# A change to a kernel

A Trainium2 kernel in raw Bass. Each change is traced through the code before it is run; then its result is given, and at the end why.

## The inputs

The reference program's inputs, by name, type and shape:

~~~text
x: float32 [6250, 256]
src: int32 [200000]
dst: int32 [200000]
L0_gnn_w1: float32 [256, 256]
L0_gnn_b1: float32 [256]
L0_gnn_g1: float32 [256]
L0_gnn_bt1: float32 [256]
L0_gnn_wg: float32 [512, 512]
L0_gnn_bg: float32 [512]
L0_gnn_gg: float32 [512]
L0_gnn_btg: float32 [512]
L0_gnn_w2: float32 [256, 512]
L0_gnn_b2: float32 [256]
L0_gnn_g2: float32 [256]
L0_gnn_bt2: float32 [256]
L0_ffn_Wr: float32 [256, 8]
L0_ffn_br: float32 [8]
L0_ffn_W1: float32 [8, 256, 256]
L0_ffn_b1: float32 [8, 256]
L0_ffn_g1: float32 [8, 256]
L0_ffn_be1: float32 [8, 256]
L0_ffn_m1: float32 [8, 256]
L0_ffn_v1: float32 [8, 256]
L0_ffn_W2: float32 [8, 256, 256]
L0_ffn_b2: float32 [8, 256]
L0_ffn_g2: float32 [8, 256]
L0_ffn_be2: float32 [8, 256]
L0_ffn_m2: float32 [8, 256]
L0_ffn_v2: float32 [8, 256]
L0_ffn_Wo: float32 [8, 256, 256]
L0_ffn_bo: float32 [8, 256]
~~~

## The kernel

This version passes the check below. Parts that the changes do not touch are left out, as marked.

~~~python
from contextlib import ExitStack
import numpy as np
import concourse.bass as bass
from concourse import mybir
F32 = mybir.dt.float32
F32R = mybir.dt.float32r
BF16 = mybir.dt.bfloat16
I32 = mybir.dt.int32
ALU = mybir.AluOpType
ACT = mybir.ActivationFunctionType
AXX = mybir.AxisListType.X
P = 128
N = 6250
C = 256
KC = C // P
E = 200000
NE = 8
NT = -(-N // P)
TPC = 7
NCH = NT // TPC
CW = TPC * P
NP = NT * P
TAIL = N - (NT - 1) * P
CUT = 512
PIECES = ((0, CUT), (CUT, CW - CUT))
# ... lines 26 to 40 stand in the diff
SLOT = 32
KSTACK = 2 * SLOT + NE
# ... lines 43 to 49 stand in the diff
        self.base = -(-nc.sbuf_base // 64) * 64
        self.top = nc.sbuf_usable_end
    def region(self, *names_sizes):
        at, out = self.base, {}
        for name, size in names_sizes:
            out[name] = at
            at += -(-size // 64) * 64
            assert at <= self.top, (name, at, self.top)
        return out, at
    def at(self, name, shape, dtype, offset):
        return self.nc.alloc_sbuf_tensor_at(name, shape, dtype, offset=offset)
def build(nc, io):
    ctx = ExitStack()
    with ctx:
        plan = Plan(nc)
        def sem(name):
            return ctx.enter_context(nc.semaphore(name))
        gates = {}
        def wait(eng, s, value):
            eng.wait_ge(s, value)
            if not isinstance(value, int):
                eng.sem_inc(gates[eng.engine], 1)
        for e, nm in ((nc.tensor, "pe"), (nc.vector, "dve"), (nc.scalar, "act"), (nc.gpsimd, "pool"), (nc.sync, "sp")):
            gates[e.engine] = sem("gate_" + nm)
        ztab = nc.dram_tensor("ztab", (NP, C), F32, kind="Internal").ap()
        res_d = nc.dram_tensor("res_d", (NP, C), F32, kind="Internal").ap()
        runs = nc.dram_tensor("runs", (N + P * WIN, C), F32, kind="Internal").ap()
        wsp = nc.dram_tensor("wsp", (NE, P, 2 * EW), F32, kind="Internal").ap()
        MAT = KC * NP * 4
        small = [("ident", P * 4), ("vecs", 2048), ("stats", 4 * 2 * NCH * 6 * 4), ("fine", 2048),
                 ("pos", NT * 4), ("pos_stage", 64)]
        common, free0 = plan.region(*small)
        ident = plan.at("ident", [P, P], F32, common["ident"])
# ... lines 83 to 85 left out
        pos_i = plan.at("pos_i", [P, NT], I32, common["pos"])
        pos_stage = plan.at("pos_stage", [P, TPC], I32, common["pos_stage"])
        def sub(base, *names_sizes):
            at, out = base, {}
            for name, size in names_sizes:
                out[name] = at
                at += -(-size // 64) * 64
                assert at <= plan.top, (name, at, plan.top)
            return out
# ... lines 95 to 100 left out
        def vec(name, j=None):
            a, k = off[name]
            return vecs[:, a:a + k] if j is None else vecs[:, a + j:a + j + 1]
# ... lines 104 to 111 left out
        def dv(name, j=None):
            a, k = der[name]
            return vecs[:, a:a + k] if j is None else vecs[:, a + j:a + j + 1]
# ... lines 115 to 117 left out
        ps = ctx.enter_context(nc.psum_tensor("ps", [P, 8, 512], F32))
# ... lines 119 to 131 left out
        def three(pe, out, pairs, first, last):
            n = len(pairs)
            for i, ((wh, wl), (xh, xl)) in enumerate(pairs):
                pe.matmul(out, wh, xh, start=first and i == 0, stop=False)
                pe.matmul(out, wh, xl, start=False, stop=False)
                r = pe.matmul(out, wl, xh, start=False, stop=last and i == n - 1)
            return r
# ... lines 139 to 142 left out
        def windows(eng, tile, dram, s):
# ... lines 144 to 146 left out
            eng.dma_start(tile[P - 1:P, 0:LASTW], dram[(P - 1) * WIN:E].rearrange("(a w) -> a w", a=1)).then_inc(s, 16)
        def tile_of(arr, c, t):
            return arr[:, bass.ds(c * TPC + t, 1), :].rearrange("p a n -> p (a n)")
        def layer_stats(dve, arr, c, s_done):
# ... lines 151 to 156 left out
            dve.sem_inc(s_done, 1)
        def layer_apply(dve, out, arr, c):
            for t in range(TPC):
                r = dve.tensor_scalar(out[:, t, :], tile_of(arr, c, t), mv1[:, t, 0:1], rs1[:, t:t + 1], ALU.subtract, ALU.mult)
            return r
        def pairs(eng, body):
            with eng.Fori(0, (NCH - 3) // 2) as i:
                body(2 * i, 0, True)
                body(2 * i + 1, 1, True)
            body(NCH - 3, 0, True)
            body(NCH - 2, 1, False)
            body(NCH - 1, 0, False)
        def chunks(eng, body):
# ... lines 170 to 185 stand in the diff
        h0l = plan.at("h0l", [P, KC, CW], F32R, q["h0l"])
        zc = plan.at("zc", [P, KC, CW], F32, q["zc"])
        tabc = plan.at("tabc", [P, TPC, C], F32, q["tabc"])
# ... lines 189 to 201 stand in the diff
        stage = plan.at("stage", [P, NG, GRP], I32, p2["stage"])
        tri = plan.at("tri", [P, P], F32, p2["tri"])
        ones = plan.at("ones", [P, P], F32, p2["ones"])
        cnt = plan.at("cnt", [P, 6, NT], F32, p2["cnt"])
        zr = plan.at("zr", [P, P], BF16, p2["zr"])
# ... lines 207 to 215 stand in the diff
        s_zero, s_idn, s_wh, s_wl, s_sgn = sem("s_zero"), sem("s_idn"), sem("s_wh"), sem("s_wl"), sem("s_sgn")
        s_mv, s_sd, s_h0, s_T, s_hi, s_lo = sem("s_mv"), sem("s_sd"), sem("s_h0"), sem("s_T"), sem("s_hi"), sem("s_lo")
        s_Z, s_zc, s_TT, s_tab, s_zst = sem("s_Z"), sem("s_zc"), sem("s_TT"), sem("s_tab"), sem("s_zst")
        s_xr, s_tfree, s_store, s_late = sem("s_xr"), sem("s_tfree"), sem("s_store"), sem("s_late")
        s_bnd, s_src = sem("s_bnd"), sem("s_src")
        s_bnv, s_bsd = sem("s_bnv"), sem("s_bsd")
        mv1 = fine[:, 0:14].rearrange("p (t n) -> p t n", n=2)
        sd1, rs1, t1 = fine[:, 14:21], fine[:, 21:28], fine[:, 28:35]
# ... lines 224 to 226 left out
        def bn_vectors(dve, blocks, gamma, beta, a, c, s_var, s_sqrt, nth):
# ... lines 228 to 230 left out
            dve.sem_inc(s_var, 1)
# ... lines 232 to 239 left out
        def bn_sqrt(act, blocks, s_var, s_sqrt, nth):
            act.wait_ge(s_var, nth)
            act.activation(bsd[:, 0:blocks], bmv[:, 0:blocks, 1], ACT.Sqrt, bias=dv("eps")).then_inc(s_sqrt, 1)
        def rows(dram, c, last):
            return dram[bass.ds(c * CW, CW), :].rearrange("(t p) n -> p t n", p=P)
        with nc.Block() as block:
            @block.sync
            def _(sp):
                sp.dma_start(vecs[:, 0:nvec], io["vecs"]).then_inc(s_vec, 16)
                sp.dma_start(w1r[:], io["w1T"]).then_inc(s_w1, 16)
                def load(c):
                    sp.dma_start(x_all[:, bass.ds(c * TPC, TPC), :], rows(io["x"], c, False)).then_inc(s_x, 16)
                def store(c, last):
                    wait(sp, s_xr, c + 1)
                    sp.dma_start(rows(res_d, c, last), x_all[:, bass.ds(c * TPC, TPC), :]).then_inc(s_store, 16)
                    wait(sp, s_tab, c + 2)
                    sp.dma_start(rows(ztab, c, last), tabc[:]).then_inc(s_store, 16)
                    if not last:
                        sp.dma_start(rows(runs, c, last), tabc[:]).then_inc(s_store, 16)
                    else:
                        a = c * CW
                        sp.dma_start(runs[a:a + (TPC - 1) * P, :].rearrange("(t p) n -> p t n", p=P),
                                     tabc[:, 0:TPC - 1, :]).then_inc(s_late, 16)
                        sp.dma_start(runs[N - TAIL:N, :], tabc[0:TAIL, TPC - 1, :]).then_inc(s_late, 16)
                    wait(sp, s_store, 48 * c + (32 if last else 48))
                    sp.sem_inc(s_tfree, 1)
# ... lines 266 to 311 left out
            def _(act):
                act.sem_inc(s_tab, 1)
                act.wait_ge(s_w1, 16)
                act.activation(w1h[:], w1r[:], ACT.Copy).then_inc(s_wh, 1)
                act.wait_ge(s_sgn, 1)
                def root(c):
                    wait(act, s_mv, c + 1)
                    act.activation(sd1, mv1[:, :, 1], ACT.Sqrt, bias=dv("eps")).then_inc(s_sd, 1)
                def hi(c):
                    wait(act, s_T, c + 1)
                    act.activation(h0h[:], psk(), ACT.Copy).then_inc(s_hi, 1)
                def z_out(c):
                    wait(act, s_zst, c + 1)
                    for m in range(KC):
                        wait(act, s_Z, 2 * c + m + 1)
# ... lines 327 to 334 stand in the diff
                root(0)
                root(1)
                hi(0)
                with act.Fori(0, NCH - 2) as c:
# ... lines 339 to 348 left out
            def _(dve):
                dve.memset(x_all[96:P, NT - 1, :], 0.0).then_inc(s_zero, 1)
                dve.sem_inc(s_tfree, 1)
                dve.sem_inc(s_zst, 1)
# ... lines 353 to 432 left out
            def _(pe):
# ... lines 434 to 441 left out
                def mm(c):
                    wait(pe, s_lo, c + 1)
                    wait(pe, s_tab, c + 1)
                    for m in range(KC):
                        for b, (a, w) in enumerate(PIECES):
                            r = three(pe, ps[:, 4 + 2 * m + b, 0:w],
                                      [((w1h[:, k, m * P:(m + 1) * P], w1l[:, k, m * P:(m + 1) * P]),
                                        (h0h[:, k, a:a + w], h0l[:, k, a:a + w])) for k in range(KC)], True, True)
                        r.then_inc(s_Z, 1)
                def table(c):
                    wait(pe, s_zc, 2 * c + 2)
                    for t in range(TPC):
                        for m in range(KC):
                            r = pe.transpose(banks(4, 4)[:, t * C + m * P:t * C + (m + 1) * P], zc[:, m, t * P:(t + 1) * P], ident[:])
                    r.then_inc(s_TT, 1)
                turn(0)
                with pe.Fori(0, NCH - 1) as c:
                    mm(c)
                    turn(c + 1)
# ... lines 461 to 477 stand in the diff
        tailT = plan.at("tailT", [P, KC, P], F32, w["tailT"])
        scan = plan.at("scan", [P, KC, P], F32, w["scan"])
# ... lines 480 to 495 stand in the diff
            @block.gpsimd
# ... lines 497 to 554 stand in the diff
                with nc.allow_non_contiguous_dma(reason="127 single elements, once"):
                    sp.dma_start(rowi[0:1, 0:P - 1], bass.AP(io["dst"].tensor, WIN - 1, [[0, 1], [WIN, P - 1]])).then_inc(s_row, 16)
# ... lines 557 to 587 stand in the diff
                        if k % GRP == GRP - 1:
# ... lines 589 to 696 stand in the diff
            def _(dve):
                lastd, firstd = ps[:, 3, 0:P], ps[:, 3, P:2 * P]
                ends, start_pen, take_pen = rowx[:, 0, :], rowx[:, 1, :], rowx[:, 2, :]
# ... lines 700 to 719 left out
                dve.tensor_tensor(fix[:], ps[:, 5, 0:C], fix[:], ALU.max).then_inc(s_p2d, 1)
            @block.tensor
            def _(pe):
                for k in range(KC):
                    r = pe.transpose(ps[:, 4, k * P:(k + 1) * P], ring[:, STEPS - 1, k * P:(k + 1) * P], ident[:])
                r.then_inc(s_c5, 1)
                pe.wait_ge(s_c6, 1)
                for k in range(KC):
                    r = pe.transpose(ps[:, 5, k * P:(k + 1) * P], tailT[:, k, :], ident[:])
                r.then_inc(s_c7, 1)
            @block.gpsimd
            def _(pool):
                pool.indirect_dma_start(fix[:], None, runs, bass.IndirectOffsetOnAxis(ap=fixi[:], axis=0)).then_inc(s_fg, 16)
# ... lines 733 to 749 stand in the diff
        def paired(eng, step):
            step(0, 0, True, False)
            with eng.Fori(0, (NCH - 3) // 2) as k:
# ... lines 753 to 756 left out
        with nc.Block() as block:
            @block.sync
            def _(sp):
                sp.dma_start(wbr[:], io["wgT"][:, KC:2 * KC, :]).then_inc(s_wb, 16)
                sp.dma_start(w2r[:], io["w2T"]).then_inc(s_w2, 16)
# ... lines 762 to 764 left out
            def _(pool):
                def body(c, last):
                    wait(pool, s_px, c + 1)
                    for t in range(TPC):
                        pool.indirect_dma_start(gm[:, t, :], None, runs,
                                                bass.IndirectOffsetOnAxis(ap=pos_stage[:, t:t + 1], axis=0)).then_inc(s_gm[t], 16)
                chunks(pool, body)
            @block.scalar
            def _(act):
                act.activation(pos_stage[:], pos_i[:, 0:TPC], ACT.Copy).then_inc(s_px, 1)
# ... lines 775 to 797 left out
                        r = dve.scalar_tensor_tensor(out=ml[:, par, k, :], in0=psk()[:, k, :], scalar=dv("a1", k),
                                                     in1=mh[:, par, k, :].bitcast(F32), op0=ALU.mult, op1=ALU.subtract)
# ... lines 800 to 823 left out
            def _(pe):
# ... lines 825 to 830 left out
                def step(c, par, first, last):
                    wait(pe, s_ml, c + 1)
                    for m in range(GM):
                        wait(pe, s_gev, GM * c + m + 1)
                        cols = slice(m * P, (m + 1) * P)
                        for b, (a, w) in enumerate(PIECES):
                            r = three(pe, ps[:, 4 + 2 * (m % 2) + b, 0:w],
                                      [((wbh[:, k, cols], wbl[:, k, cols]), (mh[:, par, k, a:a + w], ml[:, par, k, a:a + w]))
                                       for k in range(KC)], True, True)
                        r.then_inc(s_G, 1)
                        if m == 1 and not last:
                            turn(c + 1)
# ... lines 843 to 853 stand in the diff
        s_u, s_up, s_uh, s_ul, s_O, s_oev = (sem("s4_" + k) for k in "u up uh ul O oev".split())
        with nc.Block() as block:
            @block.scalar
            def _(act):
                def body(c, last):
                    for j in range(2):
                        wait(act, s_ul, 2 * c + j + 1)
                        for k in range(GM):
                            r = act.activation(u[:, j, k, :], gT[:, k, bass.ds(c * CW + j * HW, HW)], ACT.Gelu_apprx_tanh,
                                               bias=dv("cg", k), scale=dv("ag", k))
# ... lines 864 to 866 left out
                        act.activation(uh[:, j, 0:2, :], u[:, j, 0:2, :], ACT.Copy).then_inc(s_uh, 1)
# ... lines 868 to 870 left out
            def _(pool):
                def body(c, last):
                    for j in range(2):
                        wait(pool, s_u, 2 * c + j + 1)
                        wait(pool, s_O, 2 * c + j + 1)
                        pool.tensor_copy(uh[:, j, 2:GM, :], u[:, j, 2:GM, :]).then_inc(s_up, 1)
# ... lines 877 to 907 left out
            def _(pe):
                pe.sem_inc(s_O, 2)
                def body(c, last):
                    for j in range(2):
                        wait(pe, s_ul, 2 * c + j + 3)
                        wait(pe, s_oev, 2 * c + j + 1)
                        for m in range(KC):
                            cols = slice(m * P, (m + 1) * P)
# ... lines 916 to 946 left out
        s_wr, s_z, s_v, s_V, s_x1, s_mv2, s_sd2, s_hn, s_N, s_nh, s_nl, s_L, s_lg, s_LT, s_lc, s_sub, s_exp, s_w = (
            sem("s5_" + k) for k in "wr z v V x1 mv2 sd2 hn N nh nl L lg LT lc sub exp w".split())
        s_sh, s_sl, s_wT, s_wTs, s_B, s_y0, s_wrh, s_wrl, s_bos, s_bol, s_bo, s_fsd, s_fs = (
            sem("s5_" + k) for k in "sh sl wT wTs B y0 wrh wrl bos bol bo fsd fs".split())
        s_mm, s_ev, s_hl6, s_acc, s_l3, s_outx = (sem("s6_" + k) for k in "mm ev hl acc l3 outx".split())
# ... lines 952 to 958 stand in the diff
        def cols67(n):
            return banks(6, 2)[:, 0:n]
        def w3(c):
            return wv[:, c % 2, :].rearrange("p (t n) -> p t n", n=NE)
        with nc.Block() as block:
            @block.sync
            def _(sp):
                def residual(c):
                    sp.dma_start(y[:, c % 3, :, :], rows(res_d, c, False)).then_inc(s_res[c % 3], 16)
                def weights(n):
                    sp.dma_start(fw[:, n % 3, :, :, :, :].rearrange("p a j k n -> p (a j k n)").bitcast(F32), wsp[n % NE]).then_inc(s_fw[n % 3], 16)
# ... lines 970 to 1007 left out
            def _(act):
# ... lines 1009 to 1017 left out
                def norm_hi(c, h):
                    t0, t1 = BHALF[h]
# ... lines 1020 to 1086 left out
            def _(dve):
                def x_one(c, h):
                    t0, t1 = BHALF[h]
# ... lines 1090 to 1111 left out
                def norm_lo(c, h):
                    t0, t1 = BHALF[h]
# ... lines 1114 to 1136 left out
                def bias_in(c, h):
                    t0, t1 = BHALF[h]
# ... lines 1139 to 1220 left out
            def _(pe):
                def turn_v(c, h):
# ... lines 1223 to 1228 left out
                    t0, t1 = BHALF[h]
# ... lines 1230 to 1234 left out
                def turn_n(c, h):
# ... lines 1236 to 1241 left out
                    t0, t1 = BHALF[h]
# ... lines 1243 to 1269 left out
                def bias(c, h):
# ... lines 1271 to 1276 left out
                    t0, t1 = BHALF[h]
# ... lines 1278 to 1280 left out
                def layer(n, j, m, src_h, src_l):
                    cols = slice(m * P, (m + 1) * P)
# ... lines 1283 to 1348 left out
def kernel(**inputs):
# ... lines 1350 to 1352 left out
    def cols(v):
# ... lines 1354 to 1361 left out
    data = {
        "x": a["x"], "src": a["src"], "dst": a["dst"],
        "vecs": np.concatenate([cols(named[n]) for n, _ in VECS], axis=1),
        "w1T": blocks(a[g + "w1"].T), "wgT": blocks(a[g + "wg"].T), "w2T": blocks(a[g + "w2"].T),
        "Wr": blocks(a[f + "Wr"]), "br": a[f + "br"].reshape(NE, 1), "bo": a[f + "bo"],
        "Wx": np.stack([np.concatenate([blocks(a[f + k][e]).reshape(P, KC * C) for k in ("W1", "W2", "Wo")], axis=1) for e in range(NE)]),
# ... lines 1368 to 1374 left out
~~~

## The check

Each version is built for the chip and then run in the instruction-level simulator with its race detector on. The run must end, and the outputs must be finite and agree with the reference within bounds. A version can fail by a data race, a semaphore race, a deadlock, NaN or inf, wrong values, a read of memory that it has not written, or a refusal by the build. The simulator fills memory that was never written with NaN and refuses most reads of bytes that still belong to an earlier tile. The race detector takes semaphore waits and drains, with what follows from them, as order. Queue order serves between TensorE's matmuls and transposes, except in the row-tile case below; on another engine it does not order a compute instruction's write after an earlier compute instruction's read, whatever the distance. It also counts as data races, when nothing orders them, two engines on one PSUM bank and 32-partition quadrant, reads included; two matmuls from different row tiles of one tiling mode into one bank and quadrant; and two Pool instructions in which different Q7 cores both read or both write the same 16 partitions, the cores being counted from each operand's start partition. A wait on an engine's compute instruction covers its earlier compute instructions. Most reads of SBUF or PSUM bytes last written under another tensor's name are refused, padding included.

## Change 1, to the kernel above

~~~diff
--- before.py
+++ after.py
@@ -26,15 +26,18 @@
 LASTP = ((0, CUT), (CUT, CW - CUT - (NP - N)))
 HW = CW // 2
 GRP = 6
-NG = 3
+NG = 9
 STEPS = GRP * NG
-ROUNDS = 87
+ROUNDS = 29
 WIN = ROUNDS * STEPS
 GM = 4
 LASTW = E - (P - 1) * WIN
-HCOL = 27
-HGRP = HCOL // NG
-HROUNDS = WIN // HCOL
+HROUNDS = 27
+HCOL = WIN // HROUNDS
+HBLK = (7, 7, 7, 7, 6, 6, 6, 6, 6)
+HAT = tuple(sum(HBLK[:g]) for g in range(NG))
+HBIG = max(HBLK)
+HFIRST = HROUNDS - 2 * NCH
 EPS = 1e-5
 BN_EPS = 0.001
 NEG = -1.0e37
@@ -43,7 +46,7 @@
 FAR = 8191
 EW = 3 * KC * C
 STEPN = NE * (NT // TPC)
-assert NCH * TPC == NT and WIN * P >= E and HROUNDS * HCOL == WIN and HROUNDS < ROUNDS
+assert NCH * TPC == NT and WIN * P >= E and HROUNDS * HCOL == WIN and sum(HBLK) == HCOL and NE < HFIRST and HROUNDS < ROUNDS
 class Plan:
     def __init__(self, nc):
         self.nc = nc
@@ -170,16 +173,14 @@
             with eng.Fori(0, NCH - 1) as c:
                 body(c, False)
             body(NCH - 1, True)
-        places = sub(free0, ("zT", MAT), ("gT", 2 * MAT), ("ring", STEPS * C * 4), ("src", WIN * 4), ("pen", WIN * 4),
-                     ("free", 0))
-        zT = plan.at("zT", [P, KC, NP], F32, places["zT"])
+        places = sub(free0, ("ring", STEPS * C * 4), ("gT", 2 * MAT), ("src", WIN * 4), ("pen", WIN * 4), ("free", 0))
         gT = plan.at("gT", [P, GM, NP], F32, places["gT"])
         ring = plan.at("ring", [P, STEPS, C], F32, places["ring"])
         src_i = plan.at("src_i", [P, WIN], I32, places["src"])
         pen = plan.at("pen", [P, WIN], F32, places["pen"])
         q = sub(places["gT"], ("x", NT * C * 4), ("h0c", TPC * C * 4), ("h0h", KC * CW * 4), ("h0l", KC * CW * 4),
                 ("zc", KC * CW * 4), ("tabc", TPC * C * 4), ("w1", KC * C * 4), ("w1h", KC * C * 4), ("w1l", KC * C * 4))
-        assert q["w1l"] + KC * C * 4 <= places["ring"]
+        assert q["w1l"] + KC * C * 4 <= places["src"]
         x_all = plan.at("x_all", [P, NT, C], F32, q["x"])
         h0c = plan.at("h0c", [P, TPC, C], F32, q["h0c"])
         h0h = plan.at("h0h", [P, KC, CW], F32R, q["h0h"])
@@ -189,13 +190,14 @@
         w1r = plan.at("w1r", [P, KC, C], F32, q["w1"])
         w1h = plan.at("w1h", [P, KC, C], F32R, q["w1h"])
         w1l = plan.at("w1l", [P, KC, C], F32R, q["w1l"])
-        p2 = sub(places["free"], ("lo16", WIN * 2), ("hi16", WIN * 2), ("oh_lo", NG * HGRP * P * 2), ("oh_hi", NG * HGRP * NT * 2),
+        p2 = sub(places["free"], ("lo16", WIN * 2), ("hi16", WIN * 2), ("oh_lo", HBIG * P * 2), ("oh_hi", HBIG * NT * 2),
                 ("iota", P * 4), ("io_lo", P * 2), ("io_hi", NT * 2 + 2), ("stage", NG * GRP * 4), ("tri", P * 4),
-                ("ones", P * 4), ("cnt", 6 * NT * 4), ("zr", P * 2), ("rowi", 2 * P * 4), ("rowf", 2 * P * 4), ("node", NT * 4), ("fixi", 64))
+                ("ones", P * 4), ("cnt", 6 * NT * 4), ("zr", P * 2), ("rowi", 2 * P * 4), ("rowf", 2 * P * 4), ("node", NT * 4), ("fixi", 64),
+                ("wah", KC * 512 * 4), ("wal", KC * 512 * 4), ("hh", KC * 512 * 4), ("hx", KC * 512 * 4), ("zrow", 4 * C * 4))
         lo16 = plan.at("lo16", [P, WIN], BF16, p2["lo16"])
         hi16 = plan.at("hi16", [P, WIN], BF16, p2["hi16"])
-        oh_lo = plan.at("oh_lo", [P, NG, HGRP, P], BF16, p2["oh_lo"])
-        oh_hi = plan.at("oh_hi", [P, NG, HGRP, NT], BF16, p2["oh_hi"])
+        oh_lo = plan.at("oh_lo", [P, HBIG, P], BF16, p2["oh_lo"])
+        oh_hi = plan.at("oh_hi", [P, HBIG, NT], BF16, p2["oh_hi"])
         iota = plan.at("iota_i", [P, P], I32, p2["iota"])
         io_lo = plan.at("io_lo", [P, P], BF16, p2["io_lo"])
         io_hi = plan.at("io_hi", [P, NT], BF16, p2["io_hi"])
@@ -207,9 +209,9 @@
         rowi = plan.at("rowi", [1, 2 * P], I32, p2["rowi"])
         rowf = plan.at("rowf", [1, 2 * P], F32, p2["rowf"])
         node_i = plan.at("node_i", [P, NT], I32, p2["node"])
-        dst_i = plan.at("dst_i", [P, WIN], I32, p2["oh_lo"])
+        dst_i = plan.at("dst_i", [P, WIN], I32, p2["wah"])
         dig_i = plan.at("dig_i", [P, WIN], I32, places["ring"])
-        assert WIN * 4 <= NG * HGRP * P * 2
+        assert WIN * 4 <= 2 * KC * 512 * 4 and WIN * 4 <= STEPS * C * 4
         first_len = fine[:, 500:501]
         dst0 = fine[:, 501:502]
         s_x, s_xt, s_vec, s_w1, s_dst = sem("s_x"), sem("s_xt"), sem("s_vec"), sem("s_w1"), sem("s_dst")
@@ -327,8 +329,6 @@
                         act.activation(zc[:, m, :], banks(4 + 2 * m, 2)[:, 0:CW], ACT.Identity,
                                        bias=dv("sb1", m), scale=dv("sgn", m)).then_inc(s_zc, 1)
                 def keep(c):
-                    act.drain()
-                    act.activation(zT[:, :, bass.ds(c * CW, CW)], zc[:], ACT.Copy)
                     wait(act, s_TT, c + 1)
                     wait(act, s_tfree, c + 1)
                     act.activation(tabc[:].rearrange("p t n -> p (t n)"), banks(4, 4)[:, 0:TPC * C], ACT.Copy).then_inc(s_tab, 1)
@@ -461,17 +461,17 @@
                     table(c)
                 mm(NCH - 1)
                 table(NCH - 1)
-        w = sub(places["free"], ("wgh", KC * 512 * 4), ("wgl", KC * 512 * 4), ("hh", KC * HW * 4), ("hl", KC * HW * 4))
-        assert w["hl"] + KC * HW * 4 <= p2["iota"]
-        wah = plan.at("wah", [P, KC, 512], F32R, w["wgh"])
-        wal = plan.at("wal", [P, KC, 512], F32R, w["wgl"])
-        hh = plan.at("hh", [P, KC, HW], F32R, w["hh"])
-        hl = plan.at("hl", [P, KC, HW], F32R, w["hl"])
-        w = sub(places["gT"], ("wg", KC * 512 * 4), ("wgb", KC * 512 * 4), ("xr", NE * EW * 4), ("xh", 2 * EW * 4), ("xl", 2 * EW * 4))
-        assert w["xl"] + 2 * EW * 4 <= places["ring"]
+        wah = plan.at("wah", [P, KC, 512], F32R, p2["wah"])
+        wal = plan.at("wal", [P, KC, 512], F32R, p2["wal"])
+        hh = plan.at("hh", [P, KC, 512], F32R, p2["hh"])
+        hx = plan.at("hx", [P, KC, 512], F32, p2["hx"])
+        hl = plan.at("hl", [P, KC, 512], F32R, p2["hx"])
+        zrow = plan.at("zrow", [P, 4, C], F32, p2["zrow"])
+        w = sub(places["gT"], ("wg", KC * 512 * 4), ("wgb", KC * 512 * 4), ("xr", NE * EW * 4), ("xh", EW * 4), ("xl", EW * 4))
+        assert w["xl"] + EW * 4 <= places["src"]
         xr = plan.at("xr", [P, NE, EW], F32, w["xr"])
-        xh = plan.at("xh", [P, 2, EW], F32R, w["xh"])
-        xl = plan.at("xl", [P, 2, EW], F32, w["xl"])
+        xh = plan.at("xh", [P, EW], F32R, w["xh"])
+        xl = plan.at("xl", [P, EW], F32, w["xl"])
         war = plan.at("war", [P, KC, 512], F32, w["wg"])
         wbq = plan.at("wbq", [P, KC, 512], F32, w["wgb"])
         w = sub(places["free"], ("tailT", KC * P * 4), ("scan", KC * P * 4), ("fix", C * 4), ("rowx", 3 * P * 4))
@@ -480,16 +480,14 @@
         fix = plan.at("fix", [P, C], F32, w["fix"])
         rowx = plan.at("rowx", [P, 3, P], F32, w["rowx"])
         fixi = plan.at("fixi", [P, 1], I32, p2["fixi"])
-        s_g = [sem(f"s_g{k}") for k in range(STEPS)]
+        s_g = [sem(f"s_g{g}") for g in range(NG)]
         s_st = [sem(f"s_st{k}") for k in range(NG)]
         s_scan, s_stage, s_oh, s_cnt = sem("s_scan"), sem("s_stage"), sem("s_oh"), sem("s_cnt")
         s_row, s_c1, s_c2, s_c3, s_c4, s_c5, s_c6, s_c7, s_p2d = (sem(f"s_c{k}_") for k in range(9))
         s_wa, s_wd, s_bgx, s_wah, s_wal, s_hh, s_hl, s_A, s_aev = (sem("s2_" + k) for k in "wa wd bgx wah wal hh hl A aev".split())
-        s_xr, s_xh, s_xl = sem("s_xraw"), sem("s_xhi"), sem("s_xlo")
-        s_xs = [sem(f"s_xst{k}") for k in range(2)]
-        NHALF = 2 * NCH
-        BR = HROUNDS
-        assert BR + 2 * NHALF == ROUNDS - 1
+        s_xr, s_xh, s_xl, s_xs = sem("s_xraw"), sem("s_xhi"), sem("s_xlo"), sem("s_xst")
+        s_zr, s_ht, s_bg = sem("s2_zr"), sem("s2_ht"), sem("s2_bg")
+        BHALF = ((0, 4), (4, TPC))
         def run_rows(step, n):
             return runs[N:, :].rearrange("(p w) n -> p (w n)", w=WIN)[:, bass.ds(step * C, n * C)]
         with nc.Block() as block:
@@ -497,58 +495,58 @@
             def _(pool):
                 for k in range(STEPS):
                     pool.indirect_dma_start(ring[:, k, :], None, ztab,
-                                            bass.IndirectOffsetOnAxis(ap=src_i[:, k:k + 1], axis=0)).then_inc(s_g[k], 16)
+                                            bass.IndirectOffsetOnAxis(ap=src_i[:, k:k + 1], axis=0)).then_inc(s_g[k // GRP], 16)
                 with pool.Fori(1, ROUNDS) as i:
                     for g in range(NG):
                         pool.wait_ge(s_st[g], 16 * i)
-                        pool.wait_ge(s_scan, 3 * i + g - 1)
-                        wait(pool, s_stage, 3 * i + g - 2)
-                        for k in range(g * GRP, (g + 1) * GRP):
-                            pool.indirect_dma_start(ring[:, k, :], None, ztab,
-                                                    bass.IndirectOffsetOnAxis(ap=stage[:, g, k - g * GRP:k - g * GRP + 1], axis=0)
-                                                    ).then_inc(s_g[k], 16)
+                        pool.wait_ge(s_scan, NG * i + g + 2 - NG)
+                        wait(pool, s_stage, NG * i + g + 1 - NG)
+                        for k in range(GRP):
+                            pool.indirect_dma_start(ring[:, g * GRP + k, :], None, ztab,
+                                                    bass.IndirectOffsetOnAxis(ap=stage[:, g, k:k + 1], axis=0)
+                                                    ).then_inc(s_g[g], 16)
             @block.scalar
             def _(act):
                 def indices(i):
                     for g in range(NG):
-                        wait(act, s_scan, 3 * i + g - 2)
+                        wait(act, s_scan, NG * i + g + 1 - NG)
                         act.activation(stage[:, g, :], src_i[:, bass.ds(STEPS * i + g * GRP, GRP)], ACT.Copy).then_inc(s_stage, 1)
+                act.sem_inc(s_hh, 1)
                 bn_sqrt(act, KC, s_bnv, s_bsd, 1)
                 act.wait_ge(s_bnd, 1)
-                for m in range(KC):
-                    act.activation(zT[:, m, :], zT[:, m, :], ACT.Copy, scale=dv("a1", m))
-                for e in range(NE):
-                    indices(e + 1)
-                    act.wait_ge(s_xr, 16)
-                    if e >= 2:
-                        act.wait_ge(s_xs[e % 2], 32 * (e // 2))
-                    act.activation(xh[:, e % 2, :], xr[:, e, :], ACT.Copy).then_inc(s_xh, 1)
-                with act.Fori(NE + 1, BR) as i:
+                indices(1)
+                act.wait_ge(s_wd, 1)
+                act.activation(wah[:], war[:], ACT.Copy).then_inc(s_wah, 1)
+                act.wait_ge(s_xr, 16)
+                with act.Fori(0, NE) as e:
+                    indices(e + 2)
+                    wait(act, s_xs, 32 * e + 16)
+                    act.activation(xh[:], xr[:, bass.ds(e, 1), :].rearrange("p a n -> p (a n)"), ACT.Copy).then_inc(s_xh, 1)
+                with act.Fori(NE + 2, HFIRST + 1) as i:
                     indices(i)
-                indices(BR)
-                act.wait_ge(s_xs[0], 16 * NE)
-                act.wait_ge(s_xs[1], 16 * NE)
-                act.wait_ge(s_wd, 1)
-                act.wait_ge(s_cnt, NG * HROUNDS + NG)
-                act.activation(wah[:], war[:], ACT.Copy).then_inc(s_wah, 1)
-                indices(BR + 1)
+                act.wait_ge(s_xs, 32 * NE + 16)
                 act.wait_ge(s_wal, 1)
                 act.wait_ge(s_bgx, 1)
-                def half(j, last):
-                    for m in range(KC):
-                        r = act.activation(hh[:, m, :], zT[:, m, bass.ds(j * HW, HW)], ACT.Identity, bias=dv("c1", m))
-                    r.then_inc(s_hh, 1)
+                def half(c, h):
+                    t0, t1 = BHALF[h]
+                    n = (t1 - t0) * P
+                    j = 2 * c + h
+                    wait(act, s_ht, j + 1)
+                    for k in range(KC):
+                        act.activation(hx[:, k, 0:n], ps[:, 1 + k, 0:n], ACT.Identity, bias=dv("c1", k), scale=dv("a1", k))
+                    act.drain()
+                    act.activation(hh[:, :, 0:n], hx[:, :, 0:n], ACT.Copy).then_inc(s_hh, 1)
                     for m in range(GM):
                         wait(act, s_A, GM * j + m + 1)
-                        act.activation(gT[:, m, bass.ds(j * HW, HW)], ps[:, 4 + m, 0:HW], ACT.Identity, bias=dv("bgx", m)).then_inc(s_aev, 1)
-                    indices(2 * j + BR + 2)
-                    if not last:
-                        indices(2 * j + BR + 3)
-                with act.Fori(0, NHALF - 1) as j:
-                    half(j, False)
-                half(NHALF - 1, True)
+                        act.activation(gT[:, m, bass.ds(c * CW + t0 * P, n)], ps[:, 4 + m, 0:n], ACT.Identity, bias=dv("bgx", m)).then_inc(s_aev, 1)
+                    indices(HFIRST + j + 1)
+                with act.Fori(0, NCH) as c:
+                    half(c, 0)
+                    half(c, 1)
+                indices(ROUNDS - 1)
             @block.sync
             def _(sp):
+                sp.sem_inc(s_xs, 16)
                 sp.wait_ge(s_late, 32)
                 sp.dma_start(war[:], io["wgT"][:, 0:KC, :]).then_inc(s_wa, 16)
                 sp.dma_start(wbq[:], io["wgT"][:, KC:2 * KC, :]).then_inc(s_wa, 16)
@@ -557,31 +555,40 @@
                     sp.dma_start(rowi[0:1, P:2 * P - 1], bass.AP(io["dst"].tensor, WIN, [[0, 1], [WIN, P - 1]])).then_inc(s_row, 16)
                 def store(i):
                     for g in range(NG):
-                        wait(sp, s_scan, 3 * i + g + 1)
+                        wait(sp, s_scan, NG * i + g + 1)
                         sp.dma_start(run_rows(STEPS * i + g * GRP, GRP),
                                      ring[:, g * GRP:(g + 1) * GRP, :].rearrange("p s n -> p (s n)")).then_inc(s_st[g], 16)
+                def load(c, h):
+                    t0, t1 = BHALF[h]
+                    wait(sp, s_ht, 2 * c + h + 1)
+                    sp.dma_start(zrow[:, 0:t1 - t0, :], ztab[bass.ds(c * CW + t0 * P, (t1 - t0) * P), :].rearrange("(t p) n -> p t n", p=P)
+                                 ).then_inc(s_zr, 16)
                 sp.dma_start(xr[:], io["Wx"].rearrange("e p n -> p e n")).then_inc(s_xr, 16)
                 store(0)
-                for e in range(NE):
+                with sp.Fori(0, NE) as e:
                     store(e + 1)
-                    sp.wait_ge(s_xl, e + 1)
-                    sp.dma_start(wsp[e, :, 0:EW], xh[:, e % 2, :].bitcast(F32)).then_inc(s_xs[e % 2], 16)
-                    sp.dma_start(wsp[e, :, EW:2 * EW], xl[:, e % 2, :]).then_inc(s_xs[e % 2], 16)
-                with sp.Fori(NE + 1, ROUNDS) as i:
+                    wait(sp, s_xl, e + 1)
+                    sp.dma_start(wsp[bass.ds(e, 1), :, 0:EW].rearrange("a p n -> p (a n)"), xh[:].bitcast(F32)).then_inc(s_xs, 16)
+                    sp.dma_start(wsp[bass.ds(e, 1), :, EW:2 * EW].rearrange("a p n -> p (a n)"), xl[:]).then_inc(s_xs, 16)
+                with sp.Fori(NE + 1, HFIRST) as i:
+                    store(i)
+                with sp.Fori(0, NCH) as c:
+                    for h in range(2):
+                        load(c, h)
+                        store(2 * c + h + HFIRST)
+                for i in range(HROUNDS, ROUNDS):
                     store(i)
                 for g in range(NG):
                     sp.wait_ge(s_st[g], 16 * ROUNDS)
             @block.vector
             def _(dve):
-                dve.sem_inc(s_cnt, NG)
+                dve.sem_inc(s_cnt, 1)
                 bn_vectors(dve, KC, dv("tmp")[:, 0:2], vec("bt1"), dv("a1"), dv("c1"), s_bnv, s_bsd, 1)
                 dve.sem_inc(s_bnd, 1)
                 def scan_group(i, g):
+                    wait(dve, s_g[g], 16 * GRP * i + 16 * GRP)
                     for k in range(g * GRP, (g + 1) * GRP):
-                        wait(dve, s_g[k], 16 * i + 16)
-                        before = k - 1 if k else (STEPS - 1 if not isinstance(i, int) else 0)
-                        if isinstance(i, int) and i:
-                            before = (k - 1) % STEPS
+                        before = 0 if isinstance(i, int) and i == 0 and k == 0 else (k - 1) % STEPS
                         r = dve.scalar_tensor_tensor(out=ring[:, k, :], in0=ring[:, before, :],
                                                      scalar=pen[:, bass.ds(STEPS * i + k, 1)], in1=ring[:, k, :],
                                                      op0=ALU.add, op1=ALU.max)
@@ -589,108 +596,143 @@
                             r.then_inc(s_scan, 1)
                         dve.drain()
                 def one_hots(i, g):
-                    wait(dve, s_cnt, 3 * i + g + 1)
-                    at = HCOL * i + g * HGRP
-                    dve.tensor_tensor(oh_lo[:, g, :, :], lo16[:, bass.ds(at, HGRP)].unsqueeze(2).to_broadcast([P, HGRP, P]),
-                                      io_lo[:].unsqueeze(1).to_broadcast([P, HGRP, P]), ALU.is_equal)
-                    dve.tensor_tensor(oh_hi[:, g, :, :], hi16[:, bass.ds(at, HGRP)].unsqueeze(2).to_broadcast([P, HGRP, NT]),
-                                      io_hi[:].unsqueeze(1).to_broadcast([P, HGRP, NT]), ALU.is_equal).then_inc(s_oh, 1)
+                    n = HBLK[g]
+                    wait(dve, s_cnt, NG * i + g + 1)
+                    at = HCOL * i + HAT[g]
+                    dve.tensor_tensor(oh_lo[:, 0:n, :], lo16[:, bass.ds(at, n)].unsqueeze(2).to_broadcast([P, n, P]),
+                                      io_lo[:].unsqueeze(1).to_broadcast([P, n, P]), ALU.is_equal)
+                    dve.tensor_tensor(oh_hi[:, 0:n, :], hi16[:, bass.ds(at, n)].unsqueeze(2).to_broadcast([P, n, NT]),
+                                      io_hi[:].unsqueeze(1).to_broadcast([P, n, NT]), ALU.is_equal).then_inc(s_oh, 1)
+                def round_(i):
+                    for g in range(NG):
+                        scan_group(i, g)
+                        one_hots(i, g)
                 dve.tensor_copy(io_lo[:], iota[:])
                 dve.tensor_copy(io_hi[:], iota[:, 0:NT])
                 dve.drain()
-                for g in range(NG):
-                    scan_group(0, g)
-                    one_hots(0, g)
+                round_(0)
                 dve.wait_ge(s_wa, 32)
                 dve.tensor_tensor(war[:], war[:], wbq[:], ALU.subtract).then_inc(s_wd, 1)
-                for e in range(NE):
-                    for g in range(NG):
-                        scan_group(e + 1, g)
-                        one_hots(e + 1, g)
-                    dve.wait_ge(s_xh, e + 1)
-                    dve.tensor_tensor(xl[:, e % 2, :], xr[:, e, :], xh[:, e % 2, :].bitcast(F32), ALU.subtract).then_inc(s_xl, 1)
-                with dve.Fori(NE + 1, BR) as i:
+                dve.wait_ge(s_wah, 1)
+                dve.tensor_tensor(wal[:], war[:], wah[:].bitcast(F32), ALU.subtract).then_inc(s_wal, 1)
+                dve.wait_ge(s_bg, 1)
+                dve.tensor_tensor(dv("bgx"), vec("bg"), ps[:, 3, 0:GM], ALU.add).then_inc(s_bgx, 1)
+                with dve.Fori(0, NE) as e:
+                    round_(e + 1)
+                    wait(dve, s_xh, e + 1)
+                    wait(dve, s_xs, 32 * e + 16)
+                    dve.tensor_tensor(xl[:], xr[:, bass.ds(e, 1), :].rearrange("p a n -> p (a n)"), xh[:].bitcast(F32), ALU.subtract).then_inc(s_xl, 1)
+                with dve.Fori(NE + 1, HFIRST) as i:
+                    round_(i)
+                with dve.Fori(0, NCH) as c:
+                    for h in range(2):
+                        n = (BHALF[h][1] - BHALF[h][0]) * P
+                        i = 2 * c + h + HFIRST
+                        for g in range(NG):
+                            scan_group(i, g)
+                            one_hots(i, g)
+                            if g == 3:
+                                wait(dve, s_hh, 2 * c + h + 2)
+                                dve.tensor_tensor(hl[:, :, 0:n], hx[:, :, 0:n], hh[:, :, 0:n].bitcast(F32), ALU.subtract).then_inc(s_hl, 1)
+                count, total, excl, end, has, node = (cnt[:, j, :] for j in range(6))
+                def counts():
+                    dve.wait_ge(s_c1, 1)
+                    dve.tensor_copy(count, ps[:, 0, 0:NT]).then_inc(s_c2, 1)
+                    dve.tensor_copy(node, node_i[:])
+                    dve.drain()
+                    dve.tensor_scalar(has, count, 0.5, None, ALU.is_ge)
+                    dve.drain()
+                def places_of():
+                    dve.wait_ge(s_c3, 1)
+                    dve.tensor_copy(total, ps[:, 2, 0:NT])
+                    dve.drain()
+                    dve.tensor_tensor_scan(excl, total, total, 0.0, ALU.add, ALU.bypass)
+                    dve.drain()
+                    dve.tensor_tensor(excl, excl, total, ALU.subtract)
+                    dve.drain()
+                    dve.tensor_tensor(end, ps[:, 1, 0:NT], excl, ALU.add)
+                    dve.drain()
+                    dve.tensor_scalar(end, end, float(N - 1), None, ALU.add)
+                    dve.drain()
+                    dve.tensor_tensor(end, end, node, ALU.subtract)
+                    dve.drain()
+                    dve.tensor_tensor(end, end, has, ALU.mult)
+                    dve.drain()
+                    dve.tensor_tensor(end, end, node, ALU.add)
+                    dve.drain()
+                    dve.tensor_copy(pos_i[:], end)
+                def borders():
+                    dve.wait_ge(s_row, 32)
+                    dve.tensor_copy(rowf[0:1, 0:P - 1], rowi[0:1, 0:P - 1])
+                    dve.tensor_copy(rowf[0:1, P:2 * P - 1], rowi[0:1, P:2 * P - 1])
+                    dve.memset(rowf[0:1, P - 1:P], 0.0)
+                    dve.memset(rowf[0:1, 2 * P - 1:2 * P], 0.0)
+                    dve.tensor_scalar(has[:, 0:1], node[:, 0:1], float(WIN), float(N - 1), ALU.mult, ALU.add)
+                    dve.drain()
+                    dve.tensor_tensor(has[:, 0:1], has[:, 0:1], first_len, ALU.add)
+                    dve.drain()
+                    dve.tensor_copy(fixi[:], has[:, 0:1])
+                    dve.drain()
+                    dve.sem_inc(s_c4, 1)
+                for i in range(HROUNDS, ROUNDS):
                     for g in range(NG):
                         scan_group(i, g)
-                        one_hots(i, g)
-                for g in range(NG):
-                    scan_group(BR, g)
-                count, total, excl, end, has, node = (cnt[:, j, :] for j in range(6))
-                dve.wait_ge(s_c1, 1)
-                dve.tensor_copy(count, ps[:, 0, 0:NT]).then_inc(s_c2, 1)
-                dve.tensor_copy(node, node_i[:])
-                dve.drain()
-                dve.tensor_scalar(has, count, 0.5, None, ALU.is_ge)
-                dve.drain()
-                dve.wait_ge(s_wah, 1)
-                dve.tensor_tensor(wal[:], war[:], wah[:].bitcast(F32), ALU.subtract).then_inc(s_wal, 1)
-                dve.wait_ge(s_c3, 1)
-                dve.tensor_tensor(dv("bgx"), vec("bg"), ps[:, 3, 0:GM], ALU.add).then_inc(s_bgx, 1)
-                dve.tensor_copy(total, ps[:, 2, 0:NT])
-                dve.drain()
-                dve.tensor_tensor_scan(excl, total, total, 0.0, ALU.add, ALU.bypass)
-                dve.drain()
-                dve.tensor_tensor(excl, excl, total, ALU.subtract)
-                dve.drain()
-                dve.tensor_tensor(end, ps[:, 1, 0:NT], excl, ALU.add)
-                dve.drain()
-                dve.tensor_scalar(end, end, float(N - 1), None, ALU.add)
-                dve.drain()
-                dve.tensor_tensor(end, end, node, ALU.subtract)
-                dve.drain()
-                dve.tensor_tensor(end, end, has, ALU.mult)
-                dve.drain()
-                dve.tensor_tensor(end, end, node, ALU.add)
-                dve.drain()
-                dve.tensor_copy(pos_i[:], end)
-                dve.wait_ge(s_row, 32)
-                dve.tensor_copy(rowf[0:1, 0:P - 1], rowi[0:1, 0:P - 1])
-                dve.tensor_copy(rowf[0:1, P:2 * P - 1], rowi[0:1, P:2 * P - 1])
-                dve.memset(rowf[0:1, P - 1:P], 0.0)
-                dve.memset(rowf[0:1, 2 * P - 1:2 * P], 0.0)
-                dve.tensor_scalar(has[:, 0:1], node[:, 0:1], float(WIN), float(N - 1), ALU.mult, ALU.add)
-                dve.drain()
-                dve.tensor_tensor(has[:, 0:1], has[:, 0:1], first_len, ALU.add)
-                dve.drain()
-                dve.tensor_copy(fixi[:], has[:, 0:1])
-                dve.drain()
-                dve.sem_inc(s_c4, 1)
-                with dve.Fori(0, NHALF) as j:
-                    wait(dve, s_hh, j + 1)
-                    for m in range(KC):
-                        r = dve.scalar_tensor_tensor(out=hl[:, m, :], in0=zT[:, m, bass.ds(j * HW, HW)], scalar=dv("c1", m),
-                                                     in1=hh[:, m, :].bitcast(F32), op0=ALU.add, op1=ALU.subtract)
-                    r.then_inc(s_hl, 1)
-                    for i in (2 * j + BR + 1, 2 * j + BR + 2):
-                        for g in range(NG):
-                            scan_group(i, g)
+                        if i == HROUNDS and g == 0:
+                            counts()
+                        if i == HROUNDS and g == 2:
+                            places_of()
+                        if i == HROUNDS and g == 4:
+                            borders()
             @block.tensor
             def _(pe):
+                pe.sem_inc(s_aev, GM)
                 pe.matmul(ps[:, 0, 0:NT], zr[:], zr[:, 0:NT], start=True, stop=False)
-                with pe.Fori(0, HROUNDS) as i:
+                pe.wait_ge(s_wa, 32)
+                pe.wait_ge(s_bnd, 1)
+                for m in range(GM):
+                    for k in range(KC):
+                        r = pe.matmul(ps[:, 3, m:m + 1], wbq[:, k, m * P:(m + 1) * P], dv("c1", k), start=k == 0, stop=k == KC - 1)
+                r.then_inc(s_bg, 1)
+                def count_block(i, g):
+                    wait(pe, s_oh, NG * i + g + 1)
+                    for j in range(HBLK[g]):
+                        r = pe.matmul(ps[:, 0, 0:NT], oh_lo[:, j, :], oh_hi[:, j, :], start=False, stop=False)
+                    r.then_inc(s_cnt, 1)
+                def turn_z(c, h):
+                    t0, t1 = BHALF[h]
+                    wait(pe, s_zr, 32 * c + 16 * h + 16)
+                    wait(pe, s_hh, 2 * c + h + 1)
+                    for t in range(t1 - t0):
+                        for k in range(KC):
+                            r = pe.transpose(ps[:, 1 + k, t * P:(t + 1) * P], zrow[:, t, k * P:(k + 1) * P], ident[:])
+                    r.then_inc(s_ht, 1)
+                def h_part(c, h):
+                    n = (BHALF[h][1] - BHALF[h][0]) * P
+                    wait(pe, s_hl, 2 * c + h + 1)
+                    for m in range(GM):
+                        wait(pe, s_aev, 8 * c + GM * h + m + 1)
+                        cols = slice(m * P, (m + 1) * P)
+                        three(pe, ps[:, 4 + m, 0:n],
+                              [((wah[:, k, cols], wal[:, k, cols]), (hh[:, k, 0:n], hl[:, k, 0:n])) for k in range(KC)],
+                              True, True).then_inc(s_A, 1)
+                with pe.Fori(0, HFIRST) as i:
                     for g in range(NG):
-                        wait(pe, s_oh, 3 * i + g + 1)
-                        for j in range(HGRP):
-                            r = pe.matmul(ps[:, 0, 0:NT], oh_lo[:, g, j, :], oh_hi[:, g, j, :], start=False, stop=False)
-                        r.then_inc(s_cnt, 1)
+                        count_block(i, g)
+                pe.sem_inc(s_ht, 1)
+                with pe.Fori(0, NCH) as c:
+                    for h in range(2):
+                        for g in range(NG):
+                            count_block(2 * c + h + HFIRST, g)
+                            if g == 0:
+                                turn_z(c, h)
+                            if g == 3:
+                                h_part(c, h)
                 pe.matmul(ps[:, 0, 0:NT], zr[:], zr[:, 0:NT], start=False, stop=True).then_inc(s_c1, 1)
-                pe.sem_inc(s_aev, GM)
                 pe.wait_ge(s_c2, 1)
                 pe.matmul(ps[:, 1, 0:NT], tri[:], cnt[:, 0, :], start=True, stop=True)
-                for m in range(GM):
-                    for k in range(KC):
-                        pe.matmul(ps[:, 3, m:m + 1], wbq[:, k, m * P:(m + 1) * P], dv("c1", k), start=k == 0, stop=k == KC - 1)
                 pe.matmul(ps[:, 2, 0:NT], ones[:], cnt[:, 0, :], start=True, stop=True).then_inc(s_c3, 1)
                 pe.wait_ge(s_c4, 1)
                 pe.matmul(ps[:, 3, 0:2 * P], ones[0:1, :], rowf[0:1, :], start=True, stop=True)
-                with pe.Fori(0, NHALF) as j:
-                    wait(pe, s_hl, j + 1)
-                    for m in range(GM):
-                        wait(pe, s_aev, GM * j + m + 1)
-                        cols = slice(m * P, (m + 1) * P)
-                        three(pe, ps[:, 4 + m, 0:HW],
-                              [((wah[:, k, cols], wal[:, k, cols]), (hh[:, k, :], hl[:, k, :])) for k in range(KC)],
-                              True, True).then_inc(s_A, 1)
         s_fg, s_fx = sem("s_fg"), sem("s_fx")
         with nc.Block() as block:
             @block.vector
@@ -733,17 +775,18 @@
                 pool.wait_ge(s_p2d, 1)
                 pool.indirect_dma_start(runs, bass.IndirectOffsetOnAxis(ap=fixi[:], axis=0), fix[:], None).then_inc(s_fx, 16)
                 pool.wait_ge(s_fx, 16)
-        q = sub(places["ring"], ("w2h", 4 * C * 4), ("w2l", 4 * C * 4), ("wbh", KC * 512 * 4), ("wbl", KC * 512 * 4),
+        q = sub(places["ring"], ("wbh", KC * 512 * 4), ("wbl", KC * 512 * 4),
                 ("gm", TPC * C * 4), ("mh", 2 * KC * CW * 4), ("ml", 2 * KC * CW * 4))
+        assert q["ml"] + 2 * KC * CW * 4 <= free0 + MAT and free0 + MAT + 4 * C * 4 <= places["gT"]
         wbh = plan.at("wbh", [P, KC, 512], F32R, q["wbh"])
         wbl = plan.at("wbl", [P, KC, 512], F32R, q["wbl"])
         gm = plan.at("gm", [P, TPC, C], F32, q["gm"])
         mh = plan.at("mh", [P, 2, KC, CW], F32R, q["mh"])
         ml = plan.at("ml", [P, 2, KC, CW], F32R, q["ml"])
-        w2r = plan.at("w2r", [P, GM, C], F32, places["zT"])
-        wbr = plan.at("wbr", [P, KC, 512], F32, places["zT"] + GM * C * 4)
-        w2h = plan.at("w2h", [P, GM, C], F32R, q["w2h"])
-        w2l = plan.at("w2l", [P, GM, C], F32R, q["w2l"])
+        w2r = plan.at("w2r", [P, GM, C], F32, places["free"])
+        wbr = plan.at("wbr", [P, KC, 512], F32, places["free"] + GM * C * 4)
+        w2h = plan.at("w2h", [P, GM, C], F32R, free0 + MAT)
+        w2l = plan.at("w2l", [P, GM, C], F32R, places["src"])
         s_wb, s_wbh, s_wbl, s_px, s_w2, s_w2h, s_w2l = sem("s_wb"), sem("s_wbh"), sem("s_wbl"), sem("s_px"), sem("s_w2"), sem("s_w2h"), sem("s_w2l")
         s_gm = [sem(f"s_gm{t}") for t in range(TPC)]
         s_T3, s_mh, s_ml, s_G, s_gev = (sem("s3_" + k) for k in "T mh ml G gev".split())
@@ -843,11 +886,8 @@
                 turn(0)
                 pe.wait_ge(s_wbl, 1)
                 paired(pe, step)
-        q = sub(free0, ("oT", MAT), ("gT", 2 * MAT), ("w2h", 4 * C * 4), ("w2l", 4 * C * 4),
-                ("u", 2 * 4 * HW * 4), ("uh", 2 * 4 * HW * 4), ("ul", 2 * 4 * HW * 4))
-        assert q["gT"] == places["gT"]
-        oT = plan.at("oT", [P, KC, NP], F32, q["oT"])
-        assert q["w2h"] == places["ring"]
+        q = sub(places["src"], ("w2l", 4 * C * 4), ("u", 2 * 4 * HW * 4), ("uh", 2 * 4 * HW * 4), ("ul", 2 * 4 * HW * 4))
+        oT = plan.at("oT", [P, KC, NP], F32, free0)
         u = plan.at("u", [P, 2, GM, HW], F32, q["u"])
         uh = plan.at("uh", [P, 2, GM, HW], F32R, q["uh"])
         ul = plan.at("ul", [P, 2, GM, HW], F32R, q["ul"])
@@ -952,7 +992,6 @@
         s_res = [sem(f"s5_res{k}") for k in range(3)]
         s_fw = [sem(f"s6_fw{k}") for k in range(3)]
         s_out = [sem(f"s6_out{k}") for k in range(3)]
-        BHALF = ((0, 4), (4, TPC))
         LAST = NCH - 1
         PAIRS = ((0, 2), (2, 4), (4, 6), (6, 7))
         NPAIR = len(PAIRS)
~~~

### Trace

1. The diff, hunk by hunk.
 - Constants: NG 9, STEPS 54, ROUNDS 29, WIN 1566, HROUNDS 27, HCOL 58, HBLK sums to 58, HFIRST 27 - 14 = 13.
 - Layout: `zT` is dropped, `ring` goes to `free0`, and phase-1 buffers stay under `gT`. `wah`, `wal`, `hh`, `hx`/`hl` and `zrow` get slots in `p2`, with `dst_i` on `wah`. One-hots become single buffers.
 - Phase 1 `keep`: the `zT` copy and its drain go.
 - Semaphores: `s_g` is per group, `s_xs` is single, and `s_zr`, `s_ht`, `s_bg` are new. `BHALF` moves earlier.
 - Pool, Act, SP, DVE and PE of block 2 are rewritten. `ztab` rows are loaded to `zrow`, transposed to banks 1 and 2, normalised to `hx`, and split into `hh` and `hl`.
 - Later phases: `w2h`, `w2l`, `w2r` and `wbr` are placed anew.

2. Space, in bytes. `common` is 512+2048+1344+2048+256+64 = 6272. Then ring 55296, gT 100352, src 6272, pen 6272 give 174464. `p2` is 14784 up to `fixi` plus 5 x 4096 = 35264, so the end is 209728 above the base. The old sum was 187776 + 21760 = 209536. Growth is 192 bytes, and 208 KiB is 212992. The base is not printed, but 3264 bytes remain above a base of zero, so a small base fits. Phase-1 `q` needs 92160 of gT's 100352, and `xl` ends at 69632.

3. Do the grouped gathers on `s_g[g]` let a wait pass early? `wait(dve, s_g[g], 16 * GRP * i + 16 * GRP)` asks for 96 in round 0, 192 in round 1 and 2784 in round 28. Pool issues round i of group g only after `s_scan >= NG * i + g + 2 - NG`, which is group g+1 of round i-1 scanned, hence group g's earlier wait passed. The wait therefore asks for all increments that can exist. For g=8, i=1 the value is 10, group 0 of round 1, whose gather was issued earlier in the same trip. No cycle.

4. Staging. `indices(i)` waits `NG * i + g + 1 - NG`: for i=1, g=0 that is 1, round 0's group 0 scanned, so the stage slot is no longer read. Pool waits the same number on `s_stage`. Act covers rounds 1, 2 to 9, 10 to 13, 14 to 27, and 28. All 28 are present, so the counts agree.

5. Expert weights. SP starts `s_xs` at 16 and adds 32 per trip. Act and DVE wait `32 * e + 16`: 16, 48, ..., 240 at e=7, each equal to everything issued so far, since the next stores need `s_xl`. Act then waits 272 before `half`. `gT` overlays `war`, `wbq`, `xr`, `xh`, `xl`; 272 covers the last three, while `s_wal` and `s_bgx` cover the first two. This place holds.

6. One-hots and counts. `s_cnt` starts at 1; `one_hots(0,1)` waits 2, which is PE's block 0 done, so the single buffer is free. PE's start needs `s_wa` 32 and `s_bnd`, both early. PE reads `c1` after `s_bnd`; whether `bn_vectors` drains after its last write stands in lines left out. The `s_bg` group uses bank 3, apart from the bank 0 accumulation, so it clears none of that accumulation's written bits.

7. The handshake around banks 1 and 2. PE, after its 13 count rounds, runs `pe.sem_inc(s_ht, 1)`. Each `turn_z` ends with `r.then_inc(s_ht, 1)`. So `s_ht` is 1 before any transpose, 2 after half 0, 3 after half 1, and 15 after half 13.
 SP's `wait(sp, s_ht, 2 * c + h + 1)` asks 1 for half 0 and 2 for half 1: transpose j-1 done and `zrow` free. The initial increment is a credit for this loader and fits it.

8. Does Act's wait mean that transpose j is done? `half` says `wait(act, s_ht, j + 1)` with `j = 2 * c + h`. For j=0 it asks 1, met by the credit alone. For j=1 it asks 2, met by half 0's transposes. For j=13 it asks 14, met by half 12's. In every trip the wait falls one short of the transposes whose result Act reads in `act.activation(hx[:, k, 0:n], ps[:, 1 + k, 0:n], ...)`.
 Compare `s_hh`, also started at 1: PE's `turn_z` waits j+1 for the free bank and DVE waits `2 * c + h + 2` for the data. The consumer there takes the credit into account; Act on `s_ht` does not.

9. Could another wait order Act behind `turn_z(0, 0)`? Before `half(0, 0)` Act waits `s_scan` through round 12, `s_xs` 272, `s_wal` 1 and `s_bgx` 1. None depends on a transpose into bank 1. `turn_z(0, 0)` itself waits `s_zr` 16, whose load is issued only after the same credit, and `s_hh` 1, which is Act's own start increment. It also follows `count_block(13, 0)`. Nothing puts Act's read before the PE write either.
 So PE writes banks 1 and 2 on all quadrants while Act reads the same bytes, unordered. The Trainium skill on PSUM states that a TensorE write and a ScalarE read on one bank and quadrant at once raise a collision.

10. Do later trips close it? At j=1 Act has waited `s_A` up to 4, which orders it behind `h_part(0, 0)`, in block group 3 of round 13. `turn_z(0, 1)` is in round 14 and needs another load; `s_ht >= 2` is already true. `indices(14)` waits for round 13 scans, not for that transpose. Every half is exposed alike.

11. Remaining places. Deadlock: at round 13 DVE waits `s_hh` 2 at g=3, and Act, held by nothing, provides it. PE's `h_part` waits `s_hl` after group 3, and DVE's group 4 one-hots wait only for count block 3. `s_aev` starts at 4, and `8 * c + GM * h + m + 1` is the previous half's evacuation. No cycle. `counts` and `places_of` in round 27 wait for PE steps that need nothing later, and `borders` waits for `s_row` 32 from SP's row DMAs.
 `hx` and `hl` share bytes under two names. DVE reads `hx` and writes `hl` in place in one instruction, and the next `hx` write comes after `s_A` of the previous half. `dst_i` on `wah` was read before block 2, since the old code overwrote its slot in round 0. `w2l` keeps one address, `places["src"]`, in both phases.

12. Weighing. Step 8's missing order is present on every schedule, from the first half, and nothing earlier stops the build or the run. Act would consume stale contents of banks 1 and 2, so wrong values would follow too, but the unordered PSUM pair itself is the expected first failure: a data race between PE transposes and Act reads of banks 1 and 2.

Verdict before the run: it fails with a data race (chance of passing: 4 in 100).

### Result

The version read memory that it had not written, or went out of bounds.

~~~text
RuntimeError: Attempt to read data for psum tensor ps (id: 1) accessed memory that's partially uninitialized
~~~

## Why change 1 failed

Another version passed the same check. Against the failing version:

~~~diff
--- before.py
+++ after.py
@@ -531,7 +531,7 @@
                     t0, t1 = BHALF[h]
                     n = (t1 - t0) * P
                     j = 2 * c + h
-                    wait(act, s_ht, j + 1)
+                    wait(act, s_ht, j + 2)
                     for k in range(KC):
                         act.activation(hx[:, k, 0:n], ps[:, 1 + k, 0:n], ACT.Identity, bias=dv("c1", k), scale=dv("a1", k))
                     act.drain()
~~~

Act's `wait(act, s_ht, j + 1)` is one short. PE runs `pe.sem_inc(s_ht, 1)` before its first `turn_z`, and each `turn_z` adds 1, so half j's transposes are done only at `s_ht` = j + 2. For j = 0 the credit alone meets Act's wait, and Act reads `ps[:, 1 + k, 0:n]`, with n = 512, while `turn_z(0, 0)` is still filling or has not begun bank 1 or 2. No earlier printed line writes bank 1 in this Block, and phase 1's printed writes go to banks 4 to 7. The message names `ps` and "partially uninitialized"; it gives no line, but the version that passed differs in Act's wait alone, so the refused read is this Act read, made before `turn_z(0, 0)` had written every column.

The deciding rule is from the check: most reads of memory never written are refused, and this activation's read of `ps` is one of them. The count is from the code. The repair line `wait(act, s_ht, j + 2)` asks for 2 at half 0 and 15 at half 13, which is the credit plus every transpose increment up to and including that half, so it cures the fault.

A chip would be harmed: the Trainium skill on PSUM says nothing arbitrates a TensorE write against a ScalarE read of one bank and quadrant; it raises `PSUM_COLLISION` and the reader mostly gets wrong data. Without overlap, Act would normalise stale bytes. Not run on a chip.

The trace in hindsight. Steps 7 to 10 found the cause; step 12 drew the wrong outcome. It called the unordered pair "the expected first failure" and said Act would consume "stale contents of banks 1 and 2", assuming that earlier data lay there. The printed code does not support that: the zero matmul in this Block writes bank 0, the `s_bg` matmuls bank 3, and `ps[:, 1, 0:NT]` is written only after the loop. With the check's rule on unwritten memory, a read at j = 0 before the transposes end can meet unwritten words, which is the error reported. The lines of `turn` in phase 1 are left out, so what it leaves in banks 1 and 2 is not shown.

Step 11 is right that "the next `hx` write comes after `s_A` of the previous half"; the wait that does it is the `s_A` loop in `half`. Step 10's claim that nothing orders later halves holds from the printed lines. The trace named no second fault.

To carry over. When a semaphore starts with a credit that frees a buffer, check that each consumer waiting for data on it counts that credit; for the first trip, also ask whether the bytes read early were ever written, since that can decide which error comes first.
